# A change to a kernel

A Trainium2 kernel in raw Bass. Each change is traced through the code before it is run; then its result is given, and at the end why.

## The inputs

The reference program's inputs, by name, type and shape:

~~~text
x: float32 [4, 512, 512]
ctx_2048: float32 [4, 512, 512]
g_xattn: float32 [2]
g_ffn: float32 [2]
L0_xattn_Wi: float32 [1536, 16]
L0_xattn_bi: float32 [16]
L0_xattn_Wf: float32 [1536, 16]
L0_xattn_bf: float32 [16]
L0_xattn_ln_scale: float32 [512]
L0_ffn_gate_cp: float32 [8134]
L0_ffn_up_cp: float32 [8134]
L0_ffn_down_cp: float32 [8134]
L1_ffn_gate_w: float32 [2048, 512]
L1_ffn_up_w: float32 [2048, 512]
L1_ffn_down_w: float32 [512, 2048]
~~~

## The kernel

This version passes the check below. Parts that the changes do not touch are left out, as marked.

~~~python
from contextlib import ExitStack
import concourse.bass as bass
from concourse import mybir
import numpy as np
F32 = mybir.dt.float32
F16 = mybir.dt.float16
BF16 = mybir.dt.bfloat16
U32 = mybir.dt.uint32
U8 = mybir.dt.uint8
I32 = mybir.dt.int32
ALU = mybir.AluOpType
ACT = mybir.ActivationFunctionType
# ... lines 13 to 15 left out
P = 128
B, S, D = 4, 512, 512
NC = S // P
KD = D // P
TILES = B * NC
# ... lines 21 to 23 left out
INTER = 2048
KI = INTER // P
def scoped(nc, used):
    def sem(name):
        used.append(nc.alloc_semaphore(name))
        return used[-1]
    return sem
class Tally:
    def __init__(self, eng, sem, it, per):
        self.eng, self.sem, self.it, self.per, self.n = eng, sem, it, per, 0
    def inc(self, ins):
        self.n += 1
        ins.then_inc(self.sem, 1)
    def wait(self):
        self.eng.wait_ge(self.sem, self.it * self.per + self.n)
# ... lines 39 to 47 left out
    own = np.where(p // DH == c // VW, np.float32(DH ** -0.5), np.float32(0))
    gate = (np.arange(P) % ROWS_G < NH)
    return np.concatenate([ident, future, pick, own, np.arange(P)[:, None], gate[:, None]], axis=1).astype(np.float32)
CST_W = P + P + NH + HG * VW + 2
PAIRS = NH // 2
# ... lines 53 to 64 stand in the diff
        return stack.enter_context(nc.psum_tensor(name, [P, 512], F32))
    sem = scoped(nc, used)
    CTX = sb("CTX", [P, NC, D])
    KT = sb("KT", [P, B, KD, S])
    VA = sb("VA", [P, 2, NC, NH, VW])
    OUT = sb("OUT", [P, 2, NC, NH, VW])
    HN = ROOM[:, :, :].rearrange("p c (h d) -> p (c h) d", d=DH)
# ... lines 72 to 77 left out
    TM = sb("TM", [P, 17, B, NH])
# ... lines 79 to 84 left out
    ST = sb("ST", [P, NC, 6])
    MV = sb("MV", [P, B, NC, 2])
    SD = sb("SD", [P, B, NC])
    RS = sb("RS", [P, NC])
# ... lines 89 to 93 left out
    EPS = sb("EPS", [P, 3])
    T = [ps("T0")]
# ... lines 96 to 109 left out
    bias_loaded = sem("a_bias_loaded")
    consts_in, tanh_ready, eps_ready = sem("a_consts_in"), sem("a_tanh"), sem("a_eps")
    x_in, ctx_in, np_in = ([sem(f"a_{n}{b}") for b in range(B)] for n in ("x_in", "ctx_in", "np_in"))
    (w_loaded, pre_dve, pre_act, pre_pool, mv_ready, sd_ready, xn_ready, t_ready, t_taken, gates_ready,
     gates_taken, z_ready, az_ready, el_ready, v_ready, m_ready, p_ready, r_ready, uw_ready, tm_ready,
     tm_taken, dve_own) = (
        sem("a_" + n) for n in (
            "w_loaded", "pre_dve", "pre_act", "pre_pool", "mv", "sd", "xn", "t", "t_taken", "gates",
            "gates_taken", "z", "az", "el", "v", "m", "p", "r", "uw", "tm", "tm_taken", "dve_own"))
    (ctx_again, va_ready, ku_ready, out_ready, state_ready, state_taken, read_ready, read_taken, qk_ready, d_ready,
     c_ready, pv_done, o_taken, hc_ready, sq_ready, vr_ready, sv_ready, hv_ready, x_back, x_final, fin_own, ku_first, e_ready) = (
# ... lines 121 to 126 stand in the diff
        i = c * (c - 1) // 2
        heads = lambda a: a[:, :, g * P:(g + 1) * P].rearrange("p t (h d) -> p t h d", h=HG)
# ... lines 129 to 131 left out
    with nc.Block() as block:
        @block.sync
        def _(sp):
            for b in range(B):
                sp.dma_start(X[:, b * NC:(b + 1) * NC, :], xr[b]).then_inc(x_in[b], 16)
                if b == 0:
                    sp.dma_start(CST[:, :], A["shape_constants"]).then_inc(consts_in, 16)
                    for q, name in enumerate(("g_xattn", "g_ffn")):
                        sp.dma_start(tg[:, 2 * q:2 * q + 2], A[name].rearrange("(a n) -> a n", a=1).to_broadcast([P, 2])).then_inc(consts_in, 16)
                sp.dma_start(ctx_room[b], ctx[b]).then_inc(ctx_in[b], 16)
# ... lines 142 to 176 left out
        def _(pool):
# ... lines 178 to 190 left out
            def scaled(b, cs):
                pool.wait_ge(hv_ready, 2 * b + 2)
                hn = HN[:, :, :].rearrange("p (c h) d -> p c (h d)", c=NC)[:, cs, :]
# ... lines 194 to 227 left out
        def _(act):
# ... lines 229 to 248 left out
            nc.scalar.activation(EL, AZ, ACT.Exp, scale=-1.0).then_inc(pre_act, 1)
            act.wait_ge(pre_act, 1)
            nc.scalar.activation(EL, EL, ACT.Ln, bias=EPS[:, 1:2]).then_inc(el_ready, 1)
# ... lines 252 to 254 left out
            nc.scalar.copy(part(0), NM).then_inc(p_ready, 1)
            i = 0
            for c in range(1, NC):
                nc.scalar.activation(UW[:, i:i + c, :], V0[:, 0:c * P], ACT.Exp, bias=NM[:, c * P - 1:c * P]).then_inc(uw_ready, 1)
                i += c
            for q in range(1, 3):
                act.wait_ge(r_ready, q)
                nc.scalar.copy(part(q), RR).then_inc(p_ready, 1)
            for c in range(1, NC):
                nc.scalar.activation(UW[:, 5 + c, :], NM[:, c * P:(c + 1) * P], ACT.Exp, bias=FM[:, c:c + 1]).then_inc(uw_ready, 1)
            nc.scalar.activation(UW[:, 9:13, :], LD, ACT.Exp, scale=-1.0).then_inc(uw_ready, 1)
            def square(b, half):
                act.wait_ge(hc_ready, 2 * b + half + 1)
                rows = slice(half * 2 * NH, (half + 1) * 2 * NH)
                nc.scalar.activation(SQ[:, rows, :], HN[:, rows, :], ACT.Square).then_inc(sq_ready, 1)
# ... lines 270 to 275 stand in the diff
                    act.wait_ge(read_ready, n - 1)
                for j in range(HG):
                    rows, cols = slice(DH * j, DH * j + DH), slice(VW * j, VW * j + VW)
                    ins = nc.scalar.activation(
                        SS[rows, n % 2, :, cols], T[0][rows, 0:STATES].rearrange("p (c f) -> p c f", c=NC - 1)[:, :, cols],
                        ACT.Copy, scale=DH ** -0.5)
                ins.then_inc(state_taken, 1)
            act.wait_ge(tm_taken, 5)
            for b in range(B):
                for h in range(NH):
# ... lines 286 to 289 left out
                    for c in range(NC):
                        ins = nc.scalar.activation(DD[:, n % 4, c * P:(c + 1) * P], E[n % 2][:, c * P:(c + 1) * P], ACT.Exp,
                                                   bias=TM[:, 13 + c, b, h:h + 1])
# ... lines 293 to 313 left out
            def transposes(b, first):
                for n in range(8 * b + first, 8 * b + first + 4):
                    src = xn_room[b % 2] if first == 0 else ctx_room[b]
                    if first:
                        pe.wait_ge(ctx_in[b], 16)
                    if n >= 6:
                        pe.wait_ge(t_taken, n - 5)
                    for c in range(NC):
                        if n % 8 == 0:
                            pe.wait_ge(xn_ready, b * NC + c + 1)
                        last = pe.transpose(ring[n % 6][:, c * P:(c + 1) * P], src[:, c, (n % 4) * P:(n % 4 + 1) * P], idf)
                    last.then_inc(t_ready, 1)
# ... lines 326 to 441 left out
        def _(v):
# ... lines 443 to 464 left out
            def own(ins):
                n_own[0] += 1
                ins.then_inc(dve_own, 1)
            def owned():
                v.wait_ge(dve_own, n_own[0])
# ... lines 470 to 603 left out
            for n in range(HEADS):
# ... lines 605 to 621 left out
                        v.wait_ge(o_taken, b * PAIRS)
                    next(last_batch, None)
# ... lines 624 to 629 stand in the diff
                    if b == 1:
# ... lines 631 to 636 stand in the diff
            for _ in finish(B - 1):
                pass
            v.wait_ge(hv_ready, 2 * B)
            v.wait_ge(x_final, B - 1)
# ... lines 641 to 646 left out
SUB = 512
# ... lines 648 to 656 left out
CLASSES = 8
# ... lines 658 to 673 left out
        rows = np.sort(by_knot[c * ROWS_C:(c + 1) * ROWS_C])
# ... lines 675 to 681 left out
ROW_ORDER = np.concatenate([c[0] for c in row_classes()])
# ... lines 683 to 688 left out
CT_HIGH, CT_LOW, CT_AGAIN, CT_ROWS = 0, 32, 64, 64 + PIECES * POLY
def stacked(select):
    high = select.astype(np.float16)
# ... lines 692 to 696 left out
def class_constants():
# ... lines 698 to 701 left out
    moments = np.zeros((D, CLASSES, 32))
    for c, (rows, knots, centre, regions, raw) in enumerate(row_classes()):
        at = slice(c * ROWS_C, (c + 1) * ROWS_C)
        phase = t[rows * D] - i[rows * D]
        for p in range(PIECES):
# ... lines 707 to 712 left out
            high = value[3].astype(np.float16).astype(np.float64)
# ... lines 714 to 724 left out
    moments = moments.reshape(KD, P, CLASSES * 32).transpose(1, 0, 2)
    index = ROW_ORDER.reshape(INTER // P, P).T
# ... lines 727 to 766 left out
class SplineCoefficients:
    def __init__(self, nc, A, SCL, CO, scratch, stack):
        def sb(name, shape, dt=F32):
            return stack.enter_context(nc.sbuf_tensor(name, shape, dt))
        self.A, self.SCL, self.CO, self.scratch = A, SCL, CO, scratch
# ... lines 772 to 781 left out
        self.loaded, self.mx_ready, self.all_max, self.parts_ready, self.parts_stored, self.own = (
            nc.alloc_semaphore("k_" + n) for n in ("loaded", "mx", "all_max", "parts", "parts_stored", "own"))
# ... lines 784 to 790 left out
    def store(self, sp):
# ... lines 792 to 799 left out
    def vector_steps(self, v):
        WIN, CPW, COEF, CCOEF, TMP, CF, CO, PB, MX, MXA, SC, SCL = (
            self.WIN, self.CPW, self.COEF, self.CCOEF, self.TMP, self.CF, self.CO, self.PB, self.MX, self.MXA, self.SC, self.SCL)
        own, parts_ready = Tally(v, self.own, 0, 0), self.parts_ready
# ... lines 804 to 847 left out
CLASS_UNITS = 2 * INTER // SUB
DOWN_UNITS = RUNS // SUB
UNITS_W = CLASS_UNITS + DOWN_UNITS
# ... lines 851 to 857 left out
def spline_phase(nc, A, X, tg, CO, MV, RS, GW, W2, idf, scratch, natural, nat_stored, IDX, idx_loaded, features, quantiser, WF, used, stack):
    def sb(name, shape, dt=F32):
        return stack.enter_context(nc.sbuf_tensor(name, shape, dt))
    sem = nc.alloc_semaphore
    NAT = sb("NAT", [P, KI, 2, D], F16)
# ... lines 863 to 865 left out
    CT = sb("CT", [CT_ROWS, 2, INTER], F16)
# ... lines 867 to 869 left out
    ST = sb("STW", [P, TILES, 6])
    SD = sb("SDW", [P, TILES])
    EPS = sb("EPSW", [P, 1])
    PS = [stack.enter_context(nc.psum_tensor(f"SP{i}", [P, SUB], F32)) for i in range(6)]
# ... lines 874 to 879 stand in the diff
    CHUNKS = 2 * INTER // SUB
    nc.clear_and_free_semaphores(used)
    def chunk(j):
        return PS[j % 6]
    def unit(u):
        return PS[2 * ((u + 1) % 3)], PS[2 * ((u + 1) % 3) + 1]
    def rows(u):
        return NF if u < CLASS_UNITS else P
    def weights(u, part):
        if u < CLASS_UNITS:
# ... lines 890 to 896 stand in the diff
            sp.dma_start(ln, A["L0_xattn_ln_scale"].rearrange("(a d) -> a d", a=1).to_broadcast([P, D])).then_inc(ln_loaded, 16)
            sp.dma_start(SEL[:, :, :, :], A["class_select"].rearrange("r (a c f) -> r a c f", a=2, c=CLASSES)).then_inc(loaded, 16)
# ... lines 899 to 909 left out
            features.near_elements(sp, 0)
            features.keep_moments(sp, 0)
            features.near_moments(sp, 0)
            sp.dma_start(IDX[:, :], A["class_rows"]).then_inc(idx_loaded, 16)
            for k in range(0, KI, 4):
                sp.wait_ge(wl_ready, CLASS_UNITS + k + 4)
                sp.dma_start(natural.rearrange("(k p) c -> p k c", p=P)[:, k:k + 4, :],
                             NAT[:, k:k + 4, :, :].rearrange("p k a c -> p k (a c)")).then_inc(nat_stored, 16)
                if k == 0:
# ... lines 919 to 967 stand in the diff
                        act.wait_ge(features.xq_kept, 16)
                    features.high(act, 1, [TURN_UNITS.index(u)], T)
                if u in MOMENT_UNITS:
                    b, m, part = MOMENT_UNITS[u]
                    if part:
                        if b and m == 0:
# ... lines 974 to 992 stand in the diff
                banks = unit(u)
                if u in TURN_UNITS:
                    features.transposes(pe, 1, [TURN_UNITS.index(u)], T)
                if u in MOMENT_UNITS:
# ... lines 997 to 999 left out
                    features.moments(pe, b, m, range(2 * part, 2 * part + 2), T)
                if u >= 3:
                    pe.wait_ge(wf_selected, u - 2)
                if u < CLASS_UNITS:
                    t, g = divmod(u, INTER // SUB)
                    pe.wait_ge(ct_rest, (8, 12, 16)[min(u, 2)])
                    for piece in range(2):
                        for n in range(SUB // ROWS_C):
                            c = g * (SUB // ROWS_C) + n
                            last = pe.matmul(banks[piece][0:NF, n * ROWS_C:(n + 1) * ROWS_C], SEL[:, piece, c, :],
                                             CT[:, t, c * ROWS_C:(c + 1) * ROWS_C], start=True, stop=True)
                else:
                    q, n = divmod(u - CLASS_UNITS, QW // SUB)
                    if u == CLASS_UNITS:
# ... lines 1014 to 1016 left out
                        last = pe.matmul(banks[piece][:, :], PWB[:, :], RH[:, q, piece, n * SUB:(n + 1) * SUB],
                                         start=True, stop=True)
# ... lines 1019 to 1039 stand in the diff
                v.tensor_tensor(CT[CT_LOW:CT_LOW + n, t, cols], chunk(j)[0:n, :], CT[CT_HIGH:CT_HIGH + n, t, cols],
                                ALU.subtract).then_inc(ct_rest, 1)
                v.tensor_copy(CT[CT_AGAIN:CT_AGAIN + n, t, cols], CT[CT_HIGH:CT_HIGH + n, t, cols]).then_inc(ct_rest, 1)
# ... lines 1043 to 1045 left out
            for u in range(UNITS_W):
                if u == CLASS_UNITS:
                    v.wait_ge(rh_loaded, 16 * 7 * (RUNS // QW))
                v.wait_ge(wf_copied, u + 1)
# ... lines 1050 to 1071 stand in the diff
                if u in MOMENT_UNITS:
                    b, m, part = MOMENT_UNITS[u]
                    if part:
# ... lines 1075 to 1083 stand in the diff
def rounded(v, own, src, val, mag, inv, nb):
    blocks = lambda a: a.rearrange("p (n k) -> p n k", k=BLK)
    wide = lambda a: a.unsqueeze(2).to_broadcast([P, nb, BLK])
# ... lines 1087 to 1094 left out
    own.inc(v.tensor_tensor(val, val, mag, ALU.add))
# ... lines 1096 to 1108 left out
Q_TILES = 3 * QTILES
# ... lines 1110 to 1138 left out
LEAST = 1.5 * 2.0 ** 14
# ... lines 1140 to 1157 left out
class WeightQuantiser:
# ... lines 1159 to 1161 left out
    def place(self, nc, A, CO, store, stack):
        def sb(name, shape, dt=F32):
            return stack.enter_context(nc.sbuf_tensor(name, shape, dt))
        self.nc, self.raw, self.store = nc, A["ffn1_weights"], store
        self.MAG, self.LEAST = sb("MAGQ", [P, QT]), sb("LEASTQ", [P, 1])
# ... lines 1167 to 1170 left out
        sem = nc.alloc_semaphore
# ... lines 1172 to 1198 left out
    def inverses(self, v, t):
# ... lines 1200 to 1202 left out
        v.reciprocal(self.IV[:, t % 2 * QTILES:(t % 2 + 1) * QTILES, :], self.AM[:, tiles, :]).then_inc(self.inverse_ready, 1)
        v.wait_ge(self.inverse_ready, 2 * t + 1)
        v.tensor_scalar(self.AM[:, tiles, :], self.AM[:, tiles, :], self.SC[:, t:t + 1], None, ALU.mult).then_inc(self.inverse_ready, 1)
    def rounding(self, v):
        done = [0]
        def own(ins):
            done[0] += 1
            ins.then_inc(self.own, 1)
        def owned():
            v.wait_ge(self.own, done[0])
        def divide(n):
# ... lines 1214 to 1216 left out
                self.inverses(v, 2)
            v.wait_ge(self.inverse_ready, 2 * (n // QTILES) + 2)
# ... lines 1219 to 1224 stand in the diff
                            ALU.bitwise_and).then_inc(self.exponent_ready, 1)
        def add(n):
            val = self.VAL[:, n % Q_SLOTS, :]
            v.wait_ge(self.bound_ready, n + 1)
            own(v.scalar_tensor_tensor(out=val, in0=self.MAG[:, :], scalar=LEAST, in1=val, op0=ALU.add, op1=ALU.add))
        def subtract(n):
            val = self.VAL[:, n % Q_SLOTS, :]
# ... lines 1232 to 1238 stand in the diff
            chunk[what](n)
    def bound(self, act, n):
        if n == 0:
            act.wait_ge(self.least_ready, 1)
        act.wait_ge(self.exponent_ready, n + 1)
        self.nc.scalar.activation(self.MAG[:, :], self.MAG[:, :], ACT.Relu, scale=1.5 * 2.0 ** 20,
                                  bias=self.LEAST[:, 0:1]).then_inc(self.bound_ready, 1)
# ... lines 1246 to 1250 left out
    def low(self, v, n):
        v.wait_ge(self.qh_ready, n + 1)
        v.tensor_tensor(self.Q[:, n % 2, 1, :], self.VAL[:, n % Q_SLOTS, :], self.Q[:, n % 2, 0, :],
                           ALU.subtract).then_inc(self.ql_ready, 1)
    def high(self, act, n):
        act.wait_ge(self.val_ready, n + 1)
        if n >= 2:
            act.wait_ge(self.stored[n % 2], 16 * (n // 2))
        self.nc.scalar.copy(self.Q[:, n % 2, 0, :], self.VAL[:, n % Q_SLOTS, :]).then_inc(self.qh_ready, 1)
# ... lines 1260 to 1262 left out
class Features:
    def __init__(self, nc, A, X, MV, RS, idf, kept, WL, stack):
        def sb(name, shape, dt=F32):
            return stack.enter_context(nc.sbuf_tensor(name, shape, dt))
        self.nc, self.A, self.X, self.MV, self.RS, self.idf, self.kept_at = nc, A, X, MV, RS, idf, kept
        self.XN = WL[:, 0, 0:RUNS // 2].bitcast(F32).rearrange("p (c d) -> p c d", c=NC)
        self.XQ = WL[:, 0, RUNS // 2:RUNS].rearrange("p (a k s) -> p a k s", a=2, k=KD)
        self.MQ = sb("MQ0", [P, 2, 2, S], F16)
# ... lines 1271 to 1288 left out
    def near_elements(self, sp, b):
        sp.wait_ge(self.xq_kept, 16 * (b + 1))
        for r in range(WINDOWS - 1):
            self.elements(sp, b, r)
# ... lines 1293 to 1296 left out
    def near_moments(self, sp, b):
        sp.wait_ge(self.mq_kept, 16 * (b + 1))
        self.elements(sp, b, WINDOWS - 1)
        sp.dma_start(self.F[b % 2][N_RAW:NF, :, :, :], self.kept_at[b % 2, D:FEATURE_ROWS].rearrange(
            "(c f) a s -> f a c s", f=32)[0:MOMS]).then_inc(self.f_loaded[b % 2], 16)
    def in_place(self, pe, b):
        pe.wait_ge(self.f_loaded[b % 2], 16 * (WINDOWS + 1) * (b // 2 + 1))
    def norm(self, v, b, cs):
        for c in cs:
            if b:
                v.wait_ge(self.t_ready, b * KD)
            n = b * NC + c
            v.tensor_scalar(self.XN[:, c, :], self.X[:, n, :], self.MV[:, n, 0:1], self.RS[:, n:n + 1],
                            ALU.subtract, ALU.mult).then_inc(self.xn_ready, 1)
    def high(self, act, b, ks, T):
        for k in ks:
            act.wait_ge(self.t_ready, b * KD + k + 1)
            self.nc.scalar.activation(self.XQ[:, 0, k, :], T[k % 2][:, :], ACT.Copy, scale=XS).then_inc(self.xh_ready, 1)
# ... lines 1315 to 1331 left out
    def transposes(self, pe, b, ks, T):
        pe.wait_ge(self.xn_ready, b * NC + NC)
        alone = len(ks) == 1
        if not alone or ks[0] < 2:
            self.t_free(pe)
        else:
            pe.wait_ge(self.xl_ready, b * KD + ks[0] - 1)
        for k in ks:
            for c in range(NC):
                last = pe.transpose(T[k % 2][:, c * P:(c + 1) * P], self.XN[:, c, k * P:(k + 1) * P], self.idf)
            last.then_inc(self.t_ready, 1)
        if not alone or k == KD - 1:
            self.taken = self.xl_ready, b * KD + k + 1
    def moments(self, pe, b, m, ks, T):
# ... lines 1346 to 1356 left out
class FirstBatch:
    def __init__(self, nc, X, tg, idf, WH, WL, ROOM, ctx_in, stack):
        def sb(name, shape, dt=F32):
            return stack.enter_context(nc.sbuf_tensor(name, shape, dt))
        self.nc, self.X, self.tg, self.idf, self.CTX, self.ctx_in = nc, X, tg, idf, ROOM, ctx_in[0]
        self.ST = sb("ST20", [P, 2 * NC, 6])
        self.MV = sb("MV20", [P, 2 * NC, 2])
        self.SD = sb("SD20", [P, 2 * NC])
        self.RS = sb("RS20", [P, 2 * NC])
        self.NB = sb("NB20", [P, 2 * NC])
        self.EPS = sb("EPS20", [P, 1])
# ... lines 1368 to 1404 left out
    def queries(self, act):
        act.wait_ge(self.rs_ready, 1)
        for c in range(NC):
            self.nc.scalar.activation(self.XN[:, c, :], self.X[:, c, :], ACT.Identity, scale=self.RS[:, c:c + 1],
                                      bias=self.NB[:, c:c + 1]).then_inc(self.xn_ready, 1)
    def high(self, act):
        act.wait_ge(self.xn_ready, NC)
        self.nc.scalar.copy(self.Q2[:, 0, 0, :, :], self.XN[:, :, :]).then_inc(self.qh_ready, 1)
# ... lines 1413 to 1415 left out
    def top(self, v):
# ... lines 1417 to 1432 left out
    def scale(self, v, bank):
# ... lines 1434 to 1459 left out
def turned_weights(sp, store, t, part, W, done, tiles=range(QTILES)):
    for q in tiles:
        sp.dma_start_transpose(out=W[:, t, q * QT:(q + 1) * QT].rearrange("p (j c) -> p j c", c=P),
                               in_=store[t * QTILES + q, part]).then_inc(done, 16)
def ffn0_phase(nc, A, X, tg, idh, GW, W2, natural, nat_stored, IDX, idx_loaded, features, SCL, quantiser, ROOM, ctx_in, entry, stack):
    def sb(name, shape, dt=F32):
        return stack.enter_context(nc.sbuf_tensor(name, shape, dt))
    sem = nc.alloc_semaphore
# ... lines 1468 to 1472 left out
    T, GU = ([stack.enter_context(nc.psum_tensor(f"F{n}{i}", [P, 512], F32)) for i in range(2)] for n in ("T", "G"))
    DN = [stack.enter_context(nc.psum_tensor(f"FD{i}", [P, 512], F32)) for i in range(NC)]
    w2_loaded = [sem(f"c_w2{i}") for i in range(2)]
    (g_ready, u_ready, sg_ready, hm_ready, hh_ready, hl_ready, dn_ready, x_added, ds_ready) = (sem("c_" + n) for n in (
# ... lines 1477 to 1481 left out
    with nc.Block() as block:
        @block.sync
        def _(sp):
# ... lines 1485 to 1490 stand in the diff
                    if s == STAGES - 1 and n == tiles[1]:
                        sp.wait_ge(hl_ready, B * KI)
                        sp.dma_start(ROOM[:, :, :], A["ctx_2048"].rearrange("b (c p) d -> b p c d", p=P)[0]).then_inc(ctx_in[0], 16)
# ... lines 1494 to 1496 left out
                    if s + 2 < B:
                        if n == tiles[0]:
                            features.keep_elements(sp, s + 2)
                        elif n == tiles[1]:
                            sp.wait_ge(u_ready, (s + 1) * KI)
                            features.near_elements(sp, s + 2)
# ... lines 1503 to 1507 left out
        def _(pool):
            def step(b, i):
                pool.wait_ge(hh_ready, b * KI + i + 1)
                pool.tensor_tensor(HL[:, KI - 1 - i, :], HM[:, i % 2, :], HH[:, i, :], ALU.subtract).then_inc(hl_ready, 1)
# ... lines 1512 to 1522 left out
        def _(act):
# ... lines 1524 to 1528 left out
            def high(b, i):
                act.wait_ge(hm_ready, b * KI + i + 1)
                nc.scalar.copy(HH[:, i, :], HM[:, i % 2, :]).then_inc(hh_ready, 1)
# ... lines 1532 to 1635 left out
        def _(v):
            n_own = [0]
            def own(ins):
                n_own[0] += 1
                ins.then_inc(ds_ready, 1)
                v.wait_ge(ds_ready, n_own[0])
# ... lines 1642 to 1653 left out
            def add(b, c):
# ... lines 1655 to 1724 left out
class Normaliser:
    def __init__(self, nc, X, stack, banks):
        def sb(name, shape, dt=F32):
            return stack.enter_context(nc.sbuf_tensor(name, shape, dt))
        self.X = X
# ... lines 1730 to 1736 left out
        (self.sum_ready, self.all_ready, self.r_ready, self.rep_taken, self.o_taken, self.x_added) = (
            nc.alloc_semaphore("d_" + n) for n in ("sum", "all", "r", "rep_taken", "o_taken", "x_added"))
# ... lines 1739 to 1770 left out
class Tokens:
    def __init__(self, nc, X, idh, ROOM, stack):
        def sb(name, shape, dt=F32):
            return stack.enter_context(nc.sbuf_tensor(name, shape, dt))
        self.nc, self.X, self.idh = nc, X, idh
        self.ROOM = ROOM
# ... lines 1777 to 1783 left out
        self.ST = sb("ST3", [P, 6])
        self.MV = sb("MV3", [P, 4])
        self.SD = sb("SD3", [P, 2])
        self.EPS = sb("EPS3", [P, 1])
# ... lines 1788 to 1790 left out
    def deviation(self, act, tt, at=0):
        act.wait_ge(self.mv_ready, tt + 1)
        self.nc.scalar.activation(self.SD[:, at:at + 1], self.MV[:, 2 * at + 1:2 * at + 2], ACT.Sqrt,
                                  bias=self.EPS[:, 0:1]).then_inc(self.sd_ready, 1)
    def high(self, act, tt):
        act.wait_ge(self.xv_ready, tt + 1)
        self.nc.scalar.copy(self.XQ[:, 0, :], self.XV).then_inc(self.xh_ready, 1)
# ... lines 1798 to 1807 left out
    def moments(self, v, tt, at=0):
        own = Tally(v, self.s_own, tt, S_OWN)
# ... lines 1810 to 1814 left out
    def prepare(self, v, tt, at=0):
        own = Tally(v, self.x_own, tt, X_OWN)
        XN, XV, XM, XA, XI, SD = self.XN, self.XV, self.XM, self.XA, self.XI, self.SD[:, at:at + 1]
        x = self.X[:, ds(tt, 1), :]
        v.wait_ge(self.sd_ready, tt + 1)
# ... lines 1820 to 1827 left out
        own.inc(v.reciprocal(XI[:, :], XA[:, :]))
# ... lines 1829 to 1835 left out
        v.sem_inc(self.xv_ready, 1)
        yield
# ... lines 1838 to 1844 stand in the diff
    PT = sb("PT2", [P, RING, 2, S])
    SS, OS, ONE, TB = norm.SS, norm.OS, norm.ONE, norm.TB
    NQ = sb("NQ2", [P, NC, 4])
    HB = sb("HB2", [P, NC, 4], BF16)
    NP = tokens.TURNED
# ... lines 1850 to 1859 stand in the diff
    CTX = [tokens.ROOM[:, :, :], CTX1]
    VT = WH1[:, 2, :].bitcast(F32).rearrange("p (a j c) -> p a j c", a=2, j=NC)
    K2, Q2 = entry.K2, entry.Q2
# ... lines 1863 to 1865 left out
    half_loaded = sem("d_half_loaded")
    sum_ready, all_ready, r_ready, rep_taken, o_taken, x_added = (
        norm.sum_ready, norm.all_ready, norm.r_ready, norm.rep_taken, norm.o_taken, norm.x_added)
    cm_ready, cm_all, cs_ready, kh_ready, kl_ready, qh_ready, ql_ready, vt_turned, vt_ready, rs_ready, sd_ready = (
        entry.cm_ready, entry.cm_all, entry.cs_ready, entry.kh_ready, entry.kl_ready, entry.qh_ready, entry.ql_ready,
        entry.vt_turned, entry.vt_ready, entry.rs_ready, entry.sd_ready)
    (w_loaded, consts, mv_ready, xn_ready, mx_ready, mx_taken, np_ready, nt_ready, mb_ready, s_ready, p_ready,
     o_ready, added, own_sem, pool_own) = (
        sem("d_" + n) for n in (
# ... lines 1875 to 1882 left out
    with nc.Block() as block:
        @block.sync
        def _(sp):
            def weights(t, part):
                turned_weights(sp, store, t, part, (WH1, WL1)[part], w_loaded)
# ... lines 1888 to 1913 left out
        def _(pool):
# ... lines 1915 to 1917 left out
            def scale(b):
# ... lines 1919 to 1965 left out
        def _(act):
# ... lines 1967 to 1983 left out
            def high(b, cs):
                act.wait_ge(xn_ready, b)
                ins = nc.scalar.copy(Q2[:, b % 2, 0, cs, :], XN[:, cs, :])
                if cs.stop == NC:
                    ins.then_inc(qh_ready, 1)
# ... lines 1989 to 2002 left out
            for k in range(STEPS_A):
# ... lines 2004 to 2010 left out
                nc.scalar.activation(PT[:, k % RING, :, :], SB[k % 2][:, :, :], ACT.Exp,
                                     scale=CM[:, g // 2, 5:6]).then_inc(p_ready, 1)
# ... lines 2013 to 2135 left out
        def _(v):
            n_own = [0]
            def own(ins):
                n_own[0] += 1
                ins.then_inc(own_sem, 1)
            def owned():
                v.wait_ge(own_sem, n_own[0])
            v.memset(EPS[:, :], 1e-5).then_inc(consts, 1)
            def top(b, part):
# ... lines 2145 to 2162 left out
            def scale(b):
# ... lines 2164 to 2189 left out
            def slot(g, i):
                v.wait_ge(mx_ready, 8 * g + i + 1)
                if i == 0 and g:
                    v.wait_ge(np_ready, g)
                at = 2 * (i // NC)
                v.tensor_reduce(NQ[:, i % NC, at:at + 2], first_bank(g, i)[:, :, :], AX.X, ALU.max, negate=True).then_inc(mx_taken, 1)
# ... lines 2196 to 2266 left out
def ffn1_phase(nc, A, X, tg, idh, store, WH, WL, SCL, orr, stored, norm, tokens, stack):
    def sb(name, shape, dt=F32):
        return stack.enter_context(nc.sbuf_tensor(name, shape, dt))
    sem = nc.alloc_semaphore
    tokens.XT[1] = sb("XT3", [P, 2, KD, P], F16)
# ... lines 2272 to 2285 left out
    T = [stack.enter_context(nc.psum_tensor(f"HT{i}", [P, 2, 4, P], F16)) for i in range(2)]
# ... lines 2287 to 2293 left out
    with nc.Block() as block:
# ... lines 2295 to 2456 left out
        def _(v):
# ... lines 2458 to 2615 left out
            def add(tt):
# ... lines 2617 to 2667 left out
def build_program(nc, A, out):
    with ExitStack() as top:
        X = top.enter_context(nc.sbuf_tensor("X", [P, TILES, D], F32))
        CST = top.enter_context(nc.sbuf_tensor("CST", [P, CST_W], F32))
        IDB = top.enter_context(nc.sbuf_tensor("IDB", [P, P], BF16))
        IDH = top.enter_context(nc.sbuf_tensor("IDH", [P, P], F16))
        SCL = top.enter_context(nc.sbuf_tensor("SCL", [P, 3], F32))
        SCQ = top.enter_context(nc.sbuf_tensor("SCQ", [P, 3], F32))
        AM = top.enter_context(nc.sbuf_tensor("AMQ", [P, Q_TILES, QT // BLK], F32))
        MXA = top.enter_context(nc.sbuf_tensor("MXAQ", [P, 3], F32))
        SCF = top.enter_context(nc.sbuf_tensor("SCFQ", [P, 3], F32))
        CO = top.enter_context(nc.sbuf_tensor("CO", [P, 2, INTER // P, PIECES * POLY], F32))
        store = nc.dram_tensor("quantised_weights", [Q_TILES, 2, P, QT], F16).ap()
        scratch = nc.dram_tensor("spline_scratch", [3, 2, 4, RUNS], BF16).ap()
        features_kept = nc.dram_tensor("features_kept", [2, FEATURE_ROWS, 2, S], F16).ap()
# ... lines 2683 to 2688 stand in the diff
            spline = SplineCoefficients(nc, A, SCL, CO, scratch, stack)
# ... lines 2690 to 2696 stand in the diff
        entry = FirstBatch(nc, X, TG, CST[:, 0:P], WH, WL, ROOM, ctx_in, top)
# ... lines 2698 to 2705 stand in the diff
            features = Features(nc, A, X, MV, RS, CST[:, 0:P], features_kept, WL, weights)
            with ExitStack() as stack:
                spline_phase(nc, A, X, TG, CO, MV, RS, GW, W2, CST[:, 0:P], scratch, natural, nat_stored, IDX, idx_loaded, features,
                             quantiser, ROOM, used, stack)
            with ExitStack() as stack:
                quantiser.place(nc, A, CO, store, stack)
                ffn0_phase(nc, A, X, TG, IDH[:, :], GW, W2, natural, nat_stored, IDX, idx_loaded, features, SCL,
                           quantiser, ROOM, ctx_in, entry, stack)
        with ExitStack() as weights:
# ... lines 2715 to 2721 stand in the diff
        "L0_xattn_ln_scale"]
def kernel(**inputs):
# ... lines 2724 to 2739 left out
~~~

## The check

Each version is built for the chip and then run in the instruction-level simulator with its race detector on. The run must end, and the outputs must be finite and agree with the reference within bounds. A version can fail by a data race, a semaphore race, a deadlock, NaN or inf, wrong values, a read of memory that it has not written, or a refusal by the build. The simulator fills memory that was never written with NaN and refuses most reads of bytes that still belong to an earlier tile.

## Change 1, to the kernel above

~~~diff
--- before.py
+++ after.py
@@ -53,12 +53,13 @@
 HEADS = B * NH
 STATES = (NC - 1) * HG * VW
 FINISH_HEADS = (2, 12)
+STATS_HEADS = (0, 2, 3, 5)
 COEF_HEADS = (0, 1, 13, 14, 15)
 PEAKS_FIRST = 11
 PEAK_HEADS = {2: (0, 1, 4, 8, 13, 14, 15), 3: (1, 4, 8, 13, 14, 15)}
 GROUPS = NH // HG
 ROWS_G = P // B
-def mlstm_phase(nc, A, X, tg, CST, idf, idb, idh, spline, peaks, ROOM, used, stack):
+def mlstm_phase(nc, A, X, tg, CST, idf, idb, idh, spline, peaks, ROOM, MV0, RS0, used, stack):
     def sb(name, shape, dt=F32):
         return stack.enter_context(nc.sbuf_tensor(name, shape, dt))
     def ps(name):
@@ -121,6 +122,7 @@
         sem("h_" + n) for n in (
             "ctx_again", "va", "ku", "out", "state", "state_taken", "read", "read_taken", "qk", "d", "c", "pv_done",
             "o_taken", "hc", "sq", "vr", "sv", "hv", "x_back", "x_final", "fin_own", "ku_first", "e"))
+    first_mv, first_sd = sem("h_first_mv"), sem("h_first_sd")
     ctx = A["ctx_2048"].rearrange("b (c p) d -> b p c d", p=P)
     xr = A["x"].rearrange("b (c p) d -> b p c d", p=P)
     def key_products(eng, b, g, c):
@@ -270,6 +272,9 @@
             def spread(b):
                 act.wait_ge(vr_ready, 2 * b + 2)
                 nc.scalar.activation(VR[:, :], VR[:, :], ACT.Sqrt, scale=1.0 / DH, bias=EPS[:, 2:3]).then_inc(sv_ready, 1)
+                if b == B - 2:
+                    act.wait_ge(first_mv, NC)
+                    nc.scalar.activation(SD[:, 0, :], MV0[:, 0:NC, 1], ACT.Sqrt, bias=EPS[:, 0:1]).then_inc(first_sd, 1)
             def take_state(n):
                 act.wait_ge(state_ready, n + 1)
                 if n >= 2:
@@ -624,6 +629,14 @@
                 if b >= 2 and h in PEAK_HEADS[b]:
                     peaks.peak(v, peak)
                     peak += 1
+                if b == B - 1 and h in STATS_HEADS:
+                    c = STATS_HEADS.index(h)
+                    v.wait_ge(x_final, 1)
+                    own(v.bn_stats(ST[:, c, :], X[:, c, :]))
+                    if c == NC - 1:
+                        owned()
+                        for c in range(NC):
+                            v.bn_aggr(MV0[:, c, :], ST[:, c, :]).then_inc(first_mv, 1)
                 if h == NH - 1:
                     for _ in last_batch:
                         pass
@@ -631,6 +644,8 @@
                         for _ in coefficients:
                             pass
             assert peak == Q_TILES
+            v.wait_ge(first_sd, 1)
+            own(v.reciprocal(RS0[:, 0:NC], SD[:, 0, :]))
             take_pair(HEADS // 2 - 1)
             peaks.largest_here(v)
             v.wait_ge(o_taken, B * PAIRS)
@@ -874,6 +889,7 @@
     T = [stack.enter_context(nc.psum_tensor(f"ST{i}", [P, SUB], F32)) for i in range(2)]
     ln_loaded, x_scaled, x_final = sem("b_ln"), sem("b_x_scaled"), sem("b_x_final")
     loaded, pw_ready, rh_loaded = sem("b_loaded"), sem("b_pw"), sem("b_rh")
+    ct_zero_first = sem("b_ct_zero_first")
     (ct_zero, ct_ready, ct_high, ct_rest, pp_ready, wf_copied, wf_selected, wh_ready, wl_ready, st_ready, mv_ready,
      sd_ready, eps_ready) = (sem("b_" + n) for n in (
          "ct_zero", "ct", "ct_high", "ct_rest", "pp", "wf_copied", "wf_selected", "wh", "wl", "st", "mv", "sd", "eps"))
@@ -890,7 +906,11 @@
             t, g = divmod(u, INTER // SUB)
             return GW[0:NF, t, part, g * SUB:(g + 1) * SUB]
         return NAT[:, u - CLASS_UNITS, part, :]
-    ln = features.MQ[:, 0, :, :].rearrange("p a s -> p (a s)").bitcast(F32)
+    def slot(u):
+        if u < CLASS_UNITS:
+            return NAT[0:rows(u), KI - 4 + u % 4, :, :].rearrange("p a d -> p (a d)").bitcast(F32)
+        return WF[0:rows(u), u % 4, :]
+    ln = NAT[:, KI - 5, :, :].rearrange("p a d -> p (a d)").bitcast(F32)
     with nc.Block() as block:
         @block.sync
         def _(sp):
@@ -919,49 +939,50 @@
                     features.keep_elements(sp, 1)
                 elif k == 8:
                     features.keep_moments(sp, 1)
-            features.near_elements(sp, 1)
-            features.near_moments(sp, 1)
         @block.gpsimd
         def _(pool):
-            pool.memset(CT[:, :, :], 0.0).then_inc(ct_zero, 1)
+            pool.memset(CT[:, 1, :], 0.0).then_inc(ct_zero, 1)
             heads = WF[:, :, :]
-            pool.wait_ge(ln_loaded, 16)
-            pool.tensor_scalar(ln, ln, tg[:, 0:1], -1.0, ALU.mult, ALU.mult).then_inc(x_scaled, 1)
             pool.wait_ge(x_scaled, 1)
             for half in range(2):
                 cs = slice(2 * half, 2 * half + 2)
                 hn, x = heads[:, cs, :], X[:, (B - 1) * NC + 2 * half:(B - 1) * NC + 2 * half + 2, :]
                 pool.tensor_tensor(hn, hn, ln.unsqueeze(1).to_broadcast([P, 2, D]), ALU.mult).then_inc(x_scaled, 1)
                 pool.wait_ge(x_scaled, half + 2)
-                pool.tensor_tensor(x, x, hn, ALU.add).then_inc(x_final, 1)
-            for u in range(UNITS_W):
+                pool.tensor_tensor(x, x, hn, ALU.subtract).then_inc(x_final, 1)
+            for u in range(UNITS_W - 1):
                 pool.wait_ge(wh_ready, u + 1)
-                pool.tensor_tensor(weights(u, 1), WF[0:rows(u), u % 4, :], weights(u, 0), ALU.subtract).then_inc(wl_ready, 1)
+                pool.tensor_tensor(weights(u, 1), slot(u), weights(u, 0), ALU.subtract).then_inc(wl_ready, 1)
         @block.scalar
         def _(act):
             def high(u):
                 act.wait_ge(wf_selected, u + 1)
-                nc.scalar.copy(weights(u, 0), WF[0:rows(u), u % 4, :]).then_inc(wh_ready, 1)
-            act.wait_ge(eps_ready, 1)
-            act.wait_ge(mv_ready, NC)
-            nc.scalar.activation(SD[:, 0:NC], MV[:, 0:NC, 1], ACT.Sqrt, bias=EPS[:, 0:1]).then_inc(sd_ready, 1)
-            act.wait_ge(ct_zero, 1)
+                nc.scalar.copy(weights(u, 0), slot(u)).then_inc(wh_ready, 1)
+            act.wait_ge(ct_zero_first, 1)
             for j in range(CHUNKS):
+                if j == CHUNKS // 2:
+                    act.wait_ge(ln_loaded, 16)
+                    nc.scalar.activation(ln, ln, ACT.Copy, scale=tg[:, 0:1]).then_inc(x_scaled, 1)
+                    act.wait_ge(ct_zero, 1)
+                if j == 6:
+                    features.high(act, 0, range(0, 2), T)
                 act.wait_ge(ct_ready, j + 1)
                 t, g = divmod(j, INTER // SUB)
                 nc.scalar.copy(CT[CT_HIGH:CT_HIGH + PIECES * POLY, t, g * SUB:(g + 1) * SUB],
                                chunk(j)[0:PIECES * POLY, :]).then_inc(ct_high, 1)
-            features.high(act, 0, range(0, KD), T)
-            act.wait_ge(x_final, 2)
+            features.high(act, 0, range(2, 4), T)
             for u in range(UNITS_W):
+                if u == CLASS_UNITS:
+                    act.wait_ge(x_final, 2)
                 act.wait_ge(pp_ready, u + 1)
                 if u >= 4:
                     act.wait_ge(wl_ready, u - 3)
-                nc.scalar.copy(WF[0:rows(u), u % 4, :], unit(u)[0][0:rows(u), :]).then_inc(wf_copied, 1)
+                nc.scalar.copy(slot(u), unit(u)[0][0:rows(u), :]).then_inc(wf_copied, 1)
                 if u:
                     high(u - 1)
                 if u == SPREAD_UNIT:
-                    act.wait_ge(mv_ready, 2 * NC)
+                    act.wait_ge(eps_ready, 1)
+                    act.wait_ge(mv_ready, NC)
                     nc.scalar.activation(SD[:, NC:2 * NC], MV[:, NC:2 * NC, 1], ACT.Sqrt, bias=EPS[:, 0:1]).then_inc(sd_ready, 1)
                 if u in TURN_UNITS:
                     if u == TURN_UNITS[0]:
@@ -974,19 +995,20 @@
                             act.wait_ge(features.mq_kept, 16)
                         features.high_moments(act, b, [m], T)
                 if u == SCALE_UNIT:
-                    act.wait_ge(mv_ready, TILES)
+                    act.wait_ge(mv_ready, TILES - NC)
                     nc.scalar.activation(SD[:, 2 * NC:TILES], MV[:, 2 * NC:TILES, 1], ACT.Sqrt, bias=EPS[:, 0:1]).then_inc(sd_ready, 1)
             high(UNITS_W - 1)
         @block.tensor
         def _(pe):
             for j in range(CHUNKS):
                 t, g = divmod(j, INTER // SUB)
+                if j == 6:
+                    features.transposes(pe, 0, range(0, 2), T)
                 if j >= 6:
                     pe.wait_ge(ct_rest, 2 * (j - 5))
                 for n in range(SUB // P):
                     last = pe.transpose(chunk(j)[0:PIECES * POLY, n * P:(n + 1) * P], CO[:, t, g * (SUB // P) + n, :], idf)
                 last.then_inc(ct_ready, 1)
-            features.transposes(pe, 0, range(0, 2), T)
             features.transposes(pe, 0, range(2, 4), T)
             pe.wait_ge(loaded, 16 * 3)
             for u in range(UNITS_W):
@@ -1019,21 +1041,15 @@
                 last.then_inc(pp_ready, 1)
         @block.vector
         def _(v):
+            v.memset(CT[:, 0, :], 0.0).then_inc(ct_zero_first, 1)
+            features.norm(v, 0, range(NC))
             v.memset(EPS[:, :], 1e-5).then_inc(eps_ready, 1)
-            for n in range(NC):
-                v.bn_stats(ST[:, n, :], X[:, n, :]).then_inc(st_ready, 1)
-            v.wait_ge(st_ready, NC)
-            for n in range(NC):
-                v.bn_aggr(MV[:, n, :], ST[:, n, :]).then_inc(mv_ready, 1)
-            v.wait_ge(ct_zero, 1)
+            v.wait_ge(ct_zero_first, 1)
             for j in range(CHUNKS):
+                if j == CHUNKS // 2:
+                    v.wait_ge(ct_zero, 1)
                 if j == 6:
                     features.low(v, 0, range(0, 2), T)
-                if j == 2:
-                    v.wait_ge(sd_ready, 1)
-                    v.reciprocal(RS[:, 0:NC], SD[:, 0:NC]).then_inc(eps_ready, 1)
-                    v.wait_ge(eps_ready, 2)
-                    features.norm(v, 0, range(NC))
                 v.wait_ge(ct_high, j + 1)
                 t, g = divmod(j, INTER // SUB)
                 n, cols = PIECES * POLY, slice(g * SUB, (g + 1) * SUB)
@@ -1050,22 +1066,22 @@
                 v.wait_ge(pp_ready, u + 1)
                 at = u % (INTER // SUB) if u < CLASS_UNITS else u - CLASS_UNITS
                 mask = (MKC if u < CLASS_UNITS else MK)[:, :].bitcast(U8)[:, at * SUB:(at + 1) * SUB]
-                v.copy_predicated(WF[0:rows(u), u % 4, :], mask, unit(u)[1][0:rows(u), :]).then_inc(wf_selected, 1)
+                v.copy_predicated(slot(u), mask, unit(u)[1][0:rows(u), :]).then_inc(wf_selected, 1)
                 if u in STATS_UNITS:
                     n = STATS_UNITS.index(u) + NC
                     if n == (B - 1) * NC:
                         v.wait_ge(x_final, 2)
                     v.bn_stats(ST[:, n, :], X[:, n, :]).then_inc(st_ready, 1)
                     if n in (2 * NC - 1, TILES - 1):
-                        v.wait_ge(st_ready, n + 1)
+                        v.wait_ge(st_ready, n + 1 - NC)
                         for m in range(NC if n < 2 * NC else 2 * NC, n + 1):
                             v.bn_aggr(MV[:, m, :], ST[:, m, :]).then_inc(mv_ready, 1)
                 if u in NORM_UNITS:
                     half = NORM_UNITS.index(u)
                     if half == 0:
-                        v.wait_ge(sd_ready, 2)
+                        v.wait_ge(sd_ready, 1)
                         v.reciprocal(RS[:, NC:2 * NC], SD[:, NC:2 * NC]).then_inc(eps_ready, 1)
-                        v.wait_ge(eps_ready, 3)
+                        v.wait_ge(eps_ready, 2)
                     features.norm(v, 1, range(2 * half, 2 * half + 2))
                 if u in TURN_UNITS:
                     features.low(v, 1, [TURN_UNITS.index(u)], T)
@@ -1075,9 +1091,12 @@
                         features.low_moments(v, b, [m], T)
                 if u == SCALE_UNIT:
                     quantiser.scales(v)
-            v.wait_ge(sd_ready, 3)
+            v.wait_ge(sd_ready, 2)
             v.reciprocal(RS[:, 2 * NC:TILES], SD[:, 2 * NC:TILES]).then_inc(eps_ready, 1)
-            v.wait_ge(eps_ready, 4)
+            u = UNITS_W - 1
+            v.wait_ge(wh_ready, u + 1)
+            v.tensor_tensor(weights(u, 1), slot(u), weights(u, 0), ALU.subtract).then_inc(wl_ready, 1)
+            v.wait_ge(eps_ready, 3)
 BLK = 32
 QT = 1024
 QTILES = D * INTER // (P * QT)
@@ -1219,6 +1238,8 @@
             own(v.tensor_tensor(blocks, blocks, self.IV[:, n % (2 * QTILES), :].unsqueeze(2).to_broadcast([P, QT // BLK, BLK]), ALU.mult))
         def exponent(n):
             owned()
+            if n == 0:
+                v.memset(self.LEAST[:, :], -LEAST).then_inc(self.least_ready, 1)
             if n:
                 v.wait_ge(self.rounded_ready, n)
             v.tensor_scalar(self.MAG[:, :].bitcast(U32), self.VAL[:, n % Q_SLOTS, :].bitcast(U32), 0x7F800000, None,
@@ -1232,7 +1253,6 @@
             owned()
             v.scalar_tensor_tensor(out=val, in0=self.MAG[:, :], scalar=LEAST, in1=val, op0=ALU.add,
                                    op1=ALU.subtract).then_inc(self.rounded_ready, 1)
-        v.memset(self.LEAST[:, :], -LEAST).then_inc(self.least_ready, 1)
         chunk = {"divide": divide, "exponent": exponent, "add": add, "subtract": subtract}
         for what, n in rounding_order():
             yield
@@ -1485,6 +1505,8 @@
             sp.wait_ge(nat_stored, 16 * (KI // 4))
             for n in range(Q_SLOTS):
                 quantiser.load(sp, n)
+            features.near_elements(sp, 1)
+            features.near_moments(sp, 1)
             for s in range(STAGES):
                 tiles = stage_tiles(s)
                 for n in tiles:
@@ -1838,7 +1860,7 @@
         v.wait_ge(self.xh_ready, tt + 1)
         v.tensor_tensor(self.XQ[:, 1, :], XV, self.XQ[:, 0, :], ALU.subtract).then_inc(self.xl_ready, 1)
         own.done()
-def attention_phase(nc, A, X, tg, idf, store, WH1, WL1, norm, tokens, ctx_in, entry, stack):
+def attention_phase(nc, A, X, tg, idf, store, WH1, WL1, norm, tokens, ctx_in, entry, MV, moments, stack):
     def sb(name, shape, dt=F32):
         return stack.enter_context(nc.sbuf_tensor(name, shape, dt))
     sem = nc.alloc_semaphore
@@ -1850,10 +1872,7 @@
     MB = sb("MB2", [P, 2, S], BF16)
     ONES = sb("ONES2", [P, P], BF16)
     ST = sb("ST2", [P, NC, 6])
-    MV = sb("MV2", [P, NC, 2])
-    SD = sb("SD2", [P, NC])
-    RS = sb("RS2", [P, NC])
-    NB = sb("NB2", [P, NC])
+    SD, RS, NB = (moments[:, i * NC:(i + 1) * NC] for i in range(3))
     EPS = tokens.EPS
     CM = entry.CM
     XN, CTX1 = (WH1[:, 1, i * 2 * NC * S:(i + 1) * 2 * NC * S].bitcast(F32).rearrange("p (c d) -> p c d", c=NC) for i in range(2))
@@ -2683,6 +2702,8 @@
         natural = nc.dram_tensor("down_weights", [INTER, 2 * D], F16).ap()
         ROOM = top.enter_context(nc.sbuf_tensor("ROOM", [P, NC, D], F32))
         TG = top.enter_context(nc.sbuf_tensor("TG", [P, 4], F32))
+        MV = top.enter_context(nc.sbuf_tensor("MV0", [P, TILES, 2], F32))
+        RS = top.enter_context(nc.sbuf_tensor("RS0", [P, TILES], F32))
         stored = nc.alloc_semaphore("stored")
         orr = out.rearrange("b (c p) d -> p (b c) d", p=P)
         with ExitStack() as stack:
@@ -2690,7 +2711,7 @@
             peaks = WeightPeaks(nc, A, AM, MXA, stack)
             quantiser = WeightQuantiser(nc, SCQ, AM, MXA, SCF, peaks.all_max)
             used = []
-            mlstm_phase(nc, A, X, TG, CST, CST[:, 0:P], IDB[:, :], IDH[:, :], spline, peaks, ROOM, used, stack)
+            mlstm_phase(nc, A, X, TG, CST, CST[:, 0:P], IDB[:, :], IDH[:, :], spline, peaks, ROOM, MV, RS, used, stack)
         ctx_in = [nc.alloc_semaphore(f"d_ctx{b}") for b in range(B)]
         WH = top.enter_context(nc.sbuf_tensor("W1H", [P, 3, RUNS], F16))
         WL = top.enter_context(nc.sbuf_tensor("W1L", [P, 3, RUNS], F16))
@@ -2698,8 +2719,6 @@
         with ExitStack() as weights:
             GW = WH[:, 0, :].rearrange("p (t a f) -> p t a f", t=2, a=2)
             W2 = WH[:, 1:3, :].rearrange("p t (k a c) -> p (t k) a c", k=KI // 2, a=2)
-            MV = weights.enter_context(nc.sbuf_tensor("MV0", [P, TILES, 2], F32))
-            RS = weights.enter_context(nc.sbuf_tensor("RS0", [P, TILES], F32))
             nat_stored = nc.alloc_semaphore("nat_stored")
             IDX = weights.enter_context(nc.sbuf_tensor("IDX", [P, KI], I32))
             idx_loaded = nc.alloc_semaphore("idx_loaded")
@@ -2715,7 +2734,7 @@
             norm = Normaliser(nc, X, weights, weights)
             tokens = Tokens(nc, X, IDH[:, :], ROOM, weights)
             with ExitStack() as stack:
-                attention_phase(nc, A, X, TG, CST[:, 0:P], store, WH, WL, norm, tokens, ctx_in, entry, stack)
+                attention_phase(nc, A, X, TG, CST[:, 0:P], store, WH, WL, norm, tokens, ctx_in, entry, MV[:, 0:NC, :], RS, stack)
             with ExitStack() as stack:
                 ffn1_phase(nc, A, X, TG, IDH[:, :], store, WH, WL, SCQ, orr, stored, norm, tokens, stack)
 _INS = ["x", "ctx_2048", "g_xattn", "g_ffn", "L0_xattn_Wi", "L0_xattn_bi", "L0_xattn_Wf", "L0_xattn_bf",
~~~

### Trace

1. The hunks, in order.
   - mlstm gains `STATS_HEADS`, arguments `MV0, RS0`, and semaphores `first_mv`, `first_sd`. ACT's `spread(B-2)` adds a Sqrt into `SD[:, 0, :]`. DVE adds batch 0 statistics in batch 3's heads and a reciprocal into `RS0`.
   - The spline phase adds `ct_zero_first` and `slot(u)` and moves `ln` from MQ to `NAT[:, 11]`. It drops two SP calls, splits the CT memset, and moves the `ln` scaling from Pool to ACT with a sign flip. It also moves the `x_final` wait, half the feature transposes, the norm, and the last low-part subtract, and it renumbers `mv_ready`, `sd_ready`, `st_ready` and `eps_ready`.
   - The quantiser's LEAST memset moves into `exponent(0)`.
   - ffn0's SP takes `near_elements(sp, 1)` and `near_moments(sp, 1)`.
   - Attention reuses `MV[:, 0:NC]` and `RS` as MV, SD, RS and NB. MV and RS move to the top stack.

2. mlstm statistics. At b=3, heads 0, 2, 3, 5 give c=0..3. `v.wait_ge(x_final, 1)` covers batch 0, because the later `v.wait_ge(x_final, B - 1)` shows one increment per finished batch. Each `bn_stats` goes through `own`. `owned()` then waits for all four before `bn_aggr` reads ST, so the same-engine read-after-write hazard that the Trainium skill measures on VectorE is closed. The four `bn_aggr` take `first_mv` to 4 = NC, and ACT waits for exactly that.

3. Can ACT hang DVE there? `spread(2)` first waits `vr_ready` 6 and posts `sv_ready`, and only then waits `first_mv`. So `finish(2)` on DVE is never held by the new wait. If `vr_ready` 6 arrives after head 5, the wait is already met. The exact head is in left-out lines. `FINISH_HEADS = (2, 12)` spreads the steps over later heads, and `vr_ready` 6 is a second-half step, so head 5 plausibly precedes it. No printed line shows a cycle.

4. `SD[:, 0, :]` is [P,4], as is `MV0[:, 0:NC, 1]`. The DVE reciprocal waits `first_sd` 1. That chain also orders the MV0 writes before later DVE reads. `own` counts the RS0 write, and the phase ends before the spline block reads it. The inner `for c` only reuses a local that is finished with.

5. CT. CHUNKS = 2·2048/512 = 8, so t=0 for j=0..3 and t=1 for j=4..7. ACT waits `ct_zero_first` before j=0 and `ct_zero` at j=4; DVE does the same. PE reads CT at u=0 after `ct_rest` 8, which is four chunks and all of t=0. For t=1 (u≥4) it waits 16, which follows DVE's `ct_zero` wait. Both halves are zeroed before use.

6. `ln`. `NAT[:, 11, :, :]` is 1024 fp16 = 512 fp32 = D. SP loads it, and ACT waits `ln_loaded` 16 at j=4 and scales it in place with a [P,1] scale, a form of operand that the Trainium skill allows on an ACTIVATE. `x_scaled` becomes 1. Pool waits 1, then its own increments make 2 and 3, each waited for. Pool's increments come only after ACT's, so no value is ambiguous. The old form was x + h·(−ln·g) and the new one is x − h·(ln·g), so the values agree.

7. Is `ln` overwritten early? `NAT[:, 11]` is unit 8+11=19. ACT's `high(19)` follows `act.wait_ge(x_final, 2)` at u=8, and `x_final` 2 follows both Pool reads. The class slots use NAT 12..15, disjoint from 11. WF also holds Pool's `heads`. The first write to it is now `slot(8)`, behind the same wait. That answers the removed early wait. MQ no longer holds `ln`, so moments may use it sooner.

8. Slots. For u=0..7 they are NAT[12+u%4] seen as fp32 [NF,512]. u=4 rewrites NAT 12 after `wl_ready` 1. Unit 20's weights enter NAT 12 in `high(20)`, issued at u=21 after `wl_ready` 18, so all eight class reads are over. `copy_predicated` writes SBUF from PSUM as before.

9. `wl_ready` now has two incrementers: Pool gives 23, DVE one. Could DVE's increment stand in for a Pool one? DVE waits `wh_ready` 24, posted by `high(23)`, which ACT issues after `wl_ready` 20 at u=23. So Pool's first 20 precede DVE's increment. SP waits 12, 16, 20, which Pool alone meets, and 24, which needs every increment. No wait between 20 and 24 is printed. DVE's read of `slot(23)` and `weights(23, 0)` is ordered by ACT's waits on `wf_selected` 24 and by `wh_ready` 24.

10. Feature transposes. DVE normalises batch 0 first (`xn_ready` 4, no `t_ready` wait for b=0). PE at j=6 transposes k=0,1, which needs no later chunk. ACT at j=6 waits `t_ready` 1 and 2. DVE at j=6 runs `low`, fed by that ACT step. PE's chunk 6 waits `ct_rest` 2, long met. The second half waits `xl_ready` 2 through `taken`. The chain moves forward: PE, ACT, DVE.

11. Counts. At n=7, `st_ready` is 4 = 7+1−4; at n=15 it is 12. `mv_ready` is 4, then 12 = TILES−NC. `sd_ready` is 1, then 2. `eps_ready` is memset 1, reciprocals 2 and 3. ACT's first EPS use waits `eps_ready` at `SPREAD_UNIT`. All match the new constants.

12. The removed DVE waits were `st_ready`, `sd_ready` 1 and `eps_ready` 2 for batch 0. Steps 2 and 4 replace them across the phase boundary.

13. LEAST. `exponent(0)` issues the memset before the `exponent_ready` increment. `bound(0)` waits `least_ready` and then `exponent_ready` 1, so nothing waits on a later event. The yield count is unchanged.

14. SP. The near calls need `xq_kept` 32 and `mq_kept` 32, from DMAs already issued in the spline phase. PE in ffn0 waits `f_loaded[1]` by `in_place`. A later `keep_elements(sp, 3)` rewrites the same DRAM slot. Its guards are left out, but near(1) is issued well before stage 1, and PE cannot enter batch 1 before `f_loaded`.

15. Attention. RS is [P,16] and three slices of 4 fit. The last feature reads of MV and RS belong to ffn0, a finished block. Space in mlstm grows by 128+64 bytes per partition, while attention loses four tiles; the total cannot be formed.

16. Weighing. The riskiest new access is the two-engine `wl_ready` with DVE's last subtract. It closes through `act.wait_ge(wl_ready, u - 3)` at u=23 followed by `v.wait_ge(wh_ready, u + 1)`. What stays unseen is the head at which `spread(2)` is issued. No printed line leads to a fault, so the forecast is a pass.

Verdict before the run: it passes the check (chance of passing: 80 in 100).

### Result

The version passed the check. It also gave the right result on a Trainium2 chip.

## Why change 1 passed

A near version failed with a data race:

~~~text
RaceCondition: Single-core race (core 0)
WRITE(MQ0) without proper synchronization with prior op READ(MQ0) which is Pool instruction #81, but this WRITE is only synchronized with Pool instructions through #77.
Prior Instruction I-3232 :  PL TensorTensor out=[dt.float32@ROOM_set+1024:[[2048, 128], [1, 1024]]] in=[dt.float32@ROOM_set+1024:[[2048, 128], [1, 1024]], dt.float32@MQ0_set:[[1024, 128], [0, 2], [1, 512]]] op=AluOpType.mult  update:S[b_x_scaled]++1
Current Instruction I-3326 : ACT Activation wait:S[c_m]>=1 out=[dt.float16@MQ0_set:[[2048, 128], [1, 512]]] in=[dt.float32@ST0_set:[[512, 128], [1, 512]], 0, 0.25, 0] func=ActivationFunctionType.Copy  update:S[c_mh]++1
~~~

From that version to this one:

~~~diff
--- before.py
+++ after.py
@@ -911,5 +911,5 @@
             return NAT[0:rows(u), KI - 4 + u % 4, :, :].rearrange("p a d -> p (a d)").bitcast(F32)
         return WF[0:rows(u), u % 4, :]
-    ln = features.MQ[:, 0, :, :].rearrange("p a s -> p (a s)").bitcast(F32)
+    ln = NAT[:, KI - 5, :, :].rearrange("p a d -> p (a d)").bitcast(F32)
     with nc.Block() as block:
         @block.sync
@@ -1239,4 +1239,6 @@
         def exponent(n):
             owned()
+            if n == 0:
+                v.memset(self.LEAST[:, :], -LEAST).then_inc(self.least_ready, 1)
             if n:
                 v.wait_ge(self.rounded_ready, n)
@@ -1252,5 +1254,4 @@
             v.scalar_tensor_tensor(out=val, in0=self.MAG[:, :], scalar=LEAST, in1=val, op0=ALU.add,
                                    op1=ALU.subtract).then_inc(self.rounded_ready, 1)
-        v.memset(self.LEAST[:, :], -LEAST).then_inc(self.least_ready, 1)
         chunk = {"divide": divide, "exponent": exponent, "add": add, "subtract": subtract}
         for what, n in rounding_order():
~~~

The riskiest spot is the life of `ln`. The change moves ACT's `act.wait_ge(x_final, 2)` from before the unit loop to `if u == CLASS_UNITS`, u=8. ACT work in units 0 to 3 is then no longer ordered behind Pool's multiplications by `ln`; from u=4 `act.wait_ge(wl_ready, u - 3)` orders it, since Pool's subtracts follow those multiplications.

The near version kept `ln` in `features.MQ`. Its message names the pair: Pool I-3232 reads ROOM and MQ0 and updates `b_x_scaled`; ACT I-3326 writes MQ0 as fp16 with scale 0.25, waiting only on `c_m`. Likely this is `features.high_moments` in a unit before 4, where neither the moved wait nor the wait on `wl_ready` yet stands. The new place of the LEAST memset touches neither buffer.

Here `ln = NAT[:, KI - 5, :, :]` is NAT 11. Class slots use NAT 12 to 15. NAT 11 is next written for unit 8+11=19, by `high(19)`, which ACT issues at u=20, after the wait at u=8. Pool raises `x_final` to 2 only after `pool.wait_ge(x_scaled, half + 2)` reaches 3, so both reads of `ln` are over.

The rule comes from the message: a write must be synchronized with the earlier read of the same bytes. The code shows that it is met.

The trace in hindsight. The forecast was right. Step 7 decided it: it placed `ln` in NAT 11, put its overwrite in `high(19)` behind `x_final` 2, and noted that MQ was freed for the moments. Step 16 instead named the shared `wl_ready` as the riskiest access; step 9's closing of it recounts correctly (23 Pool increments and one from DVE make 24).



Step 3 (the head at which `spread(2)` is issued) and step 14 (the guards on the kept DRAM slot) rested on left-out lines, and step 15 left the space total open. The pass settles that the build found room and that the simulator's run met no deadlock or race there; the chip's right result is reported separately.

To carry over. When a wait moves later in an engine's loop, list every buffer whose reads it ordered and find the first write to each by that engine before the wait's new place. A scratch value borrowed from another buffer must be moved to bytes first overwritten after the wait, unless another wait orders their first overwrite behind its last read.
